# Re-dividing on-chip buffer slots between the large and half-size pools, and shortening the run of blocks that use the seven-product first layer

A Trainium2 kernel in Tile, reviewed for correctness before it was run.

## The reference

~~~python
import numpy as np
import jax
import jax.numpy as jnp
def _softmax(x, axis=-1):
    return jax.nn.softmax(x, axis=axis)
def _gelu(x):
    return jax.nn.gelu(x, approximate=True)
def _silu(x):
    return jax.nn.silu(x)
def _sigmoid(x):
    return jax.nn.sigmoid(x)
def _layernorm(x, axis=-1, eps=1e-05):
    m = jnp.mean(x, axis=axis, keepdims=True)
    v = jnp.var(x, axis=axis, keepdims=True)
    return (x - m) / jnp.sqrt(v + eps)
def _scatter_add(tgt, idx, src, axis=0):
    return tgt.at[idx].add(src)
def _segment_sum(src, seg, n):
    return jax.ops.segment_sum(src, seg, n)
kernel_name = 'mk_adaln_ffn_d1_seqx_r4_644fcb'
def setup_inputs(seed: int=0):
    np.random.seed(seed)
    _w = jnp.asarray
    def _rec_inputs():
        import jax
        import jax.numpy as jnp
        _rk = jax.random.key(seed)
        x = -7.109e-05 + 0.9999 * jax.random.normal(jax.random.fold_in(_rk, 1), (128, 64, 512), jnp.float32)
        _lenS = 64 - jax.random.randint(jax.random.fold_in(_rk, 7), (128,), 0, max(1, 64 // 4) + 1, jnp.int32)
        _lenS2 = 64 - jax.random.randint(jax.random.fold_in(_rk, 8), (128,), 0, max(1, 64 // 4) + 1, jnp.int32)
        itok_B_1_198 = jax.random.randint(jax.random.fold_in(_rk, 11), (128,), 1, 199, jnp.int32)
        return (x, itok_B_1_198)
    x, itok_B_1_198 = _rec_inputs()
    def _L0_cond_setup():
        import jax, jax.numpy as jnp
        import numpy as np
        B, C, T = (128, 64, 512)
        S, D = (200, 64)
        key = jax.random.key(seed)
        k1, k2, k3 = jax.random.split(key, 3)
        x = jax.random.normal(k1, (B, C, T), dtype=jnp.float32)
        conditions = jax.random.randint(k2, (B,), 0, S, dtype=jnp.int64)
        weights = jax.random.normal(k3, (S, C, D), dtype=jnp.float32) / jnp.sqrt(jnp.float32(C))
        return {'x': x, 'conditions': conditions, 'weights': weights}
    _L0_cond_all = _L0_cond_setup()
    _L0_cond_in = {k: v for k, v in _L0_cond_all.items() if k in ('weights',)}
    del _L0_cond_all
    def _L0_ffn_setup():
        import jax, jax.numpy as jnp
        import numpy as np
        THRESHOLD = 0.05
        ACT_BITS = 4
        QMAX = 2 ** (ACT_BITS - 1) - 1
        EPS = 1e-08
        def ternarize(W, threshold):
            absW = jnp.abs(W)
            delta = threshold * jnp.max(absW)
            mask = absW > delta
            n = jnp.maximum(jnp.sum(mask), 1)
            alpha = jnp.sum(jnp.where(mask, absW, 0.0)) / n
            Wt = alpha * jnp.sign(W) * mask
            return W + jax.lax.stop_gradient(Wt - W)
        def ternary_linear(x, W, b, threshold=THRESHOLD):
            Wq = ternarize(W, threshold)
            return jnp.einsum('bsd,hd->bsh', x, Wq) + b
        def fp4_activation(x):
            scale = jnp.max(jnp.abs(x)) / QMAX + EPS
            q = jnp.clip(jnp.round(x / scale), -QMAX, QMAX) * scale
            return x + jax.lax.stop_gradient(q - x)
        key = jax.random.key(seed)
        k1, k2, k3, k4, k5 = jax.random.split(key, 5)
        B, S, D, H = (2, 1024, 512, 2048)
        x = jax.random.normal(k1, (B, S, D), dtype=jnp.float32)
        W1 = jax.random.normal(k2, (H, D), dtype=jnp.float32) * (1.0 / np.sqrt(D))
        b1 = jax.random.normal(k3, (H,), dtype=jnp.float32) * 0.02
        W2 = jax.random.normal(k4, (D, H), dtype=jnp.float32) * (1.0 / np.sqrt(H))
        b2 = jax.random.normal(k5, (D,), dtype=jnp.float32) * 0.02
        return {'x': x, 'W1': W1, 'b1': b1, 'W2': W2, 'b2': b2}
    _L0_ffn_all = _L0_ffn_setup()
    _L0_ffn_in = {k: v for k, v in _L0_ffn_all.items() if k in ('W1', 'b1', 'W2', 'b2')}
    del _L0_ffn_all
    return {'x': x, 'itok_B_1_198': itok_B_1_198, 'L0_cond_weights': _L0_cond_in['weights'], 'L0_ffn_W1': _L0_ffn_in['W1'], 'L0_ffn_b1': _L0_ffn_in['b1'], 'L0_ffn_W2': _L0_ffn_in['W2'], 'L0_ffn_b2': _L0_ffn_in['b2']}
def reference(x, itok_B_1_198, L0_cond_weights, L0_ffn_W1, L0_ffn_b1, L0_ffn_W2, L0_ffn_b2):
    import jax
    import jax.numpy as jnp
    def _L0_cond_ref(x, conditions, weights):
        import jax, jax.numpy as jnp
        import numpy as np
        B, C, T = (128, 64, 512)
        S, D = (200, 64)
        w = weights[conditions]
        return jnp.einsum('bct,bcd->bdt', x, w)
    def _L0_ffn_ref(x, W1, b1, W2, b2):
        import jax, jax.numpy as jnp
        import numpy as np
        THRESHOLD = 0.05
        ACT_BITS = 4
        QMAX = 2 ** (ACT_BITS - 1) - 1
        EPS = 1e-08
        def ternarize(W, threshold):
            absW = jnp.abs(W)
            delta = threshold * jnp.max(absW)
            mask = absW > delta
            n = jnp.maximum(jnp.sum(mask), 1)
            alpha = jnp.sum(jnp.where(mask, absW, 0.0)) / n
            Wt = alpha * jnp.sign(W) * mask
            return W + jax.lax.stop_gradient(Wt - W)
        def ternary_linear(x, W, b, threshold=THRESHOLD):
            Wq = ternarize(W, threshold)
            return jnp.einsum('bsd,hd->bsh', x, Wq) + b
        def fp4_activation(x):
            scale = jnp.max(jnp.abs(x)) / QMAX + EPS
            q = jnp.clip(jnp.round(x / scale), -QMAX, QMAX) * scale
            return x + jax.lax.stop_gradient(q - x)
        h = ternary_linear(x, W1, b1)
        h = jax.nn.gelu(h, approximate=False)
        y = ternary_linear(h, W2, b2)
        return fp4_activation(y)
    x = x + _L0_ffn_ref(_L0_cond_ref(x, itok_B_1_198, L0_cond_weights), L0_ffn_W1, L0_ffn_b1, L0_ffn_W2, L0_ffn_b2)
    return x
_drawn_inputs = setup_inputs
def setup_inputs(seed=0):
    import zlib
    import numpy as np
    out = dict(_drawn_inputs(seed))
    spreads = {}
    factors = {}
    for name, (base, spread) in spreads.items():
        noise = np.random.default_rng([zlib.crc32(name.encode()), seed]).standard_normal(out[name].shape)
        drawn = base * np.exp(spread * noise) if base else spread * noise
        out[name] = jnp.asarray(drawn.astype(out[name].dtype))
    for name, factor in factors.items():
        out[name] = (out[name] * factor).astype(out[name].dtype)
    return out
~~~

## The kernel before

This version gave wrong values:

~~~text
output 0 (128, 64, 512): relative error 1.668e-01 (under 2e-2 is asked for); farthest at (31, 17, 55): 0.8737838864326477 for -1.3174426555633545
~~~

~~~python
from contextlib import ExitStack
import concourse.bass as bass
import concourse.tile as tile
from concourse import bass_isa, mybir
from concourse._compat import with_exitstack
from concourse.masks import make_identity
F32 = mybir.dt.float32
BF16 = mybir.dt.bfloat16
F32R = mybir.dt.float32r
F8 = mybir.dt.float8e4
I8 = mybir.dt.int8
I32 = mybir.dt.int32
AF = mybir.ActivationFunctionType
ALU = mybir.AluOpType
AX = mybir.AxisListType
PSUM = bass.MemoryType.PSUM
P = 128
THRESHOLD = 0.05
QMAX = 7.0
EPS = 1e-8
class InOrder:
    def __init__(self, tc, engine):
        self._tc, self._engine = tc, engine
    def __getattr__(self, name):
        make = getattr(self._engine, name)
        return lambda *args, **kw: self._tc.keep_in_program_order(make(*args, **kw))
@with_exitstack
def tile_cond_ternary_ffn(
    ctx: ExitStack,
    tc: tile.TileContext,
    x: bass.AP,
    conditions: bass.AP,
    weights: bass.AP,
    W1: bass.AP,
    b1: bass.AP,
    W2: bass.AP,
    b2: bass.AP,
    out: bass.AP,
):
    nc = tc.nc
    pe, act, dve, pool, sp = (
        InOrder(tc, e) for e in (nc.tensor, nc.scalar, nc.vector, nc.gpsimd, nc.sync)
    )
    B, C, T = x.shape
    S, _, D = weights.shape
    H = W1.shape[0]
    assert 2 * C == P and 2 * D == P and W1.shape[1] == T and C == D
    NT = T // P
    NH = H // P
    PAIRS = 4
    BLK = PAIRS * P
    NB = B // (2 * PAIRS)
    NG = 4
    GH = NH // NG
    WCH = GH * T
    LAG = 2
    SEVEN = range(2, 12)
    HALF = BLK // 2
    const = ctx.enter_context(tc.tile_pool(name="const", bufs=1))
    big = ctx.enter_context(tc.tile_pool(name="big", bufs=20))
    gather = ctx.enter_context(tc.tile_pool(name="gather", bufs=PAIRS))
    half = ctx.enter_context(tc.tile_pool(name="half", bufs=10))
    ps_c = ctx.enter_context(tc.tile_pool(name="ps_c", bufs=2, space=PSUM))
    ps_h = ctx.enter_context(tc.tile_pool(name="ps_h", bufs=2, space=PSUM))
    ps_y = ctx.enter_context(tc.tile_pool(name="ps_y", bufs=1, space=PSUM))
    x_blk = x.rearrange("(n j p) c t -> n (p c) j t", j=PAIRS, p=2)
    out_blk = out.rearrange("(n j p) c t -> n (p c) j t", j=PAIRS, p=2)
    def pair_of_pairs(h):
        return slice(h * PAIRS // 2, (h + 1) * PAIRS // 2)
    def load_x(n):
        xt = big.tile([P, PAIRS, T], F32, tag="big", name=f"xt_{n}")
        for h in range(2):
            js = pair_of_pairs(h)
            sp.dma_start(out=xt[:, js, :], in_=x_blk[n][:, js, :])
        return [xt[:, pair_of_pairs(h), :] for h in range(2)]
    def half_x(n, h):
        xt = half.tile([P, PAIRS // 2, T], F32, tag="half", name=f"xt_{n}_{h}")
        sp.dma_start(out=xt, in_=x_blk[n][:, pair_of_pairs(h), :])
        return xt
    def split_x(n):
        return [half_x(n, h) for h in range(2)]
    first = big.tile([P, 5, max(B, P)], F32, tag="big", name="first")
    cond_i = first[:, 0, :B].bitcast(I32)
    sp.dma_start(out=cond_i, in_=conditions.partition_broadcast(P))
    nat1, nat2 = [], []
    for g in range(NG):
        w = big.tile([P, GH, T], F32, tag="big", name=f"nat1_{g}")
        rows1 = W1[g * GH * P : (g + 1) * GH * P, :].rearrange("(k p) t -> p k t", p=P)
        for ks in [slice(0, GH)] if g < NG - 1 else [slice(0, GH // 2), slice(GH // 2, GH)]:
            sp.dma_start(out=w[:, ks, :], in_=rows1[:, ks, :])
        nat1.append(w)
    x_next = load_x(0)
    b1n = first[:NH, 4, :P]
    sp.dma_start(out=b1n, in_=b1.rearrange("(k p) -> k p", p=P))
    for g in range(NG):
        w = big.tile([P, NT, GH * P], F32, tag="big", name=f"nat2_{g}")
        sp.dma_start(
            out=w,
            in_=W2[:, g * GH * P : (g + 1) * GH * P].rearrange("(i p) h -> p i h", p=P),
        )
        nat2.append(w)
    b2b = const.tile([P, T], F32)
    sp.dma_start(out=b2b, in_=b2.partition_broadcast(P))
    ident_b = const.tile([P, P], BF16)
    make_identity(nc, ident_b)
    ident_f = const.tile([P, P], F32)
    make_identity(nc, ident_f)
    ones_b = const.tile([P, P], BF16)
    pool.memset(ones_b, 1.0)
    ones_f = const.tile([P, P], F32)
    pool.memset(ones_f, 1.0)
    chan = const.tile([P, 1], I32)
    for h in range(2):
        pool.iota(chan[h * C : (h + 1) * C, :], pattern=[[0, 1]], base=0, channel_multiplier=1)
    chan_f = const.tile([P, 1], F32)
    dve.tensor_copy(chan_f, chan)
    rows = const.tile([P, B // 2], I32)
    cond_f = first[:, 1, :B]
    dve.tensor_copy(cond_f, cond_i)
    wrap = first[:, 2, :B]
    dve.tensor_scalar(wrap, cond_f, 0.0, float(S), ALU.is_lt, ALU.mult)
    dve.tensor_tensor(cond_f, cond_f, wrap, ALU.add)
    dve.tensor_scalar(cond_f, cond_f, 0.0, float(S - 1), ALU.max, ALU.min)
    cond_2 = cond_f.rearrange("p (j two) -> p j two", two=2)
    def half_of(h):
        return slice(h * C, (h + 1) * C)
    for h in range(2):
        dve.tensor_scalar(
            rows[half_of(h), :],
            cond_2[half_of(h), :, h],
            float(C),
            chan_f[half_of(h), :],
            ALU.mult,
            ALU.add,
        )
    table = weights.rearrange("s c d -> (s c) d")
    diag = const.tile([P, PAIRS, P], F32)
    pool.memset(diag, 0.0)
    def fetch(n, j):
        pair = n * PAIRS + j
        wg = gather.tile([P, D], F32, tag="wg", name=f"wg_{pair}")
        pool.indirect_dma_start(
            out=wg[:, :],
            out_offset=None,
            in_=table,
            in_offset=bass.IndirectOffsetOnAxis(ap=rows[:, pair : pair + 1], axis=0),
        )
        return wg
    def place(j, wg):
        for h in range(2):
            pool.tensor_copy(diag[half_of(h), j, h * D : (h + 1) * D], wg[half_of(h), :])
    def parts(n):
        return [big.tile([P, NT, BLK], F32R, tag="big", name=f"x{k}_{n}") for k in range(2)]
    def split(src, hi, lo, engine=dve):
        act.copy(hi, src)
        engine.tensor_tensor(lo, src, hi, ALU.subtract)
    def mix(xt, j, pc):
        for c in range(NT):
            pe.matmul(
                out=pc[:, c, :],
                lhsT=xt[j // 2][:, j % 2, c * P : (c + 1) * P],
                rhs=diag[:, j, :],
                start=True,
                stop=True,
            )
    def condition(n, j, xt, two):
        pc = ps_c.tile([P, NT, P], F32, tag="pc", name=f"pc_{n}_{j}")
        mix(xt, j, pc)
        split(pc, *(t[:, :, j * P : (j + 1) * P] for t in two))
    w1t = big.tile([P, NH, NT, P], F8, tag="big", name="w1t")
    w1t_f = w1t.rearrange("p h c k -> p h (c k)")
    w2t = big.tile([P, NH, T], F8, tag="big", name="w2t")
    def spread(top1, out, wide_top):
        dve.tensor_copy(wide_top, top1.to_broadcast([P, P]))
        tops = ps_c.tile([P, P], F32, tag="pc", name=f"tops_{out.name}")
        pe.transpose(tops, wide_top, ident_f)
        return tops
    def thresholds(w, top, room):
        top1 = const.tile([P, 1], F32, name=f"top1_{w}")
        dve.tensor_reduce(top1, top, AX.X, ALU.max)
        delta = const.tile([P, 1], F32, name=f"delta_{w}")
        tops = spread(top1, delta, room)
        yield
        dve.tensor_reduce(delta, tops, AX.X, ALU.max)
        dve.tensor_scalar(delta, delta, THRESHOLD, None, ALU.mult)
        minus = const.tile([P, 1], F32, name=f"minus_{w}")
        dve.tensor_scalar(minus, delta, -1.0, None, ALU.mult)
        yield delta, minus
    def alpha_of(w, sums, count):
        dve.tensor_scalar(count, count, 1.0, None, ALU.max)
        dve.reciprocal(count, count)
        alpha = const.tile([P, 1], F32, name=f"alpha_{w}")
        dve.tensor_tensor(alpha, sums, count, ALU.mult)
        return alpha
    def turn(dst, src, name):
        pt = ps_c.tile([P, len(src), NT, P], BF16, tag="pc", name=f"pt_{name}")
        for i, tiles in enumerate(src):
            for c, t in enumerate(tiles):
                pe.transpose(pt[:, i, c, :], t, ident_b)
        return lambda engine, dst=dst, i=slice(0, len(src)): (
            engine.copy(dst, pt[:, i], saturate=False)
            if engine is act
            else engine.tensor_copy(dst, pt[:, i], saturate=False)
        )
    def turn1(g, i, sign):
        hc = g * GH + 2 * i
        return turn(
            w1t[:, hc : hc + 2],
            [
                [sign[:, (2 * i + k) * T + c * P :][:, :P] for c in range(NT)]
                for k in range(2)
            ],
            f"1_{g}_{i}",
        )
    def turn2(g, i, sign):
        hc = g * GH + 2 * i
        return turn(
            w2t[:, hc : hc + 2].rearrange("p k (c d) -> p k c d", c=NT),
            [
                [sign[:, c * GH * P + (2 * i + k) * P :][:, :P] for c in range(NT)]
                for k in range(2)
            ],
            f"2_{g}_{i}",
        )
    def flat(w):
        return w.rearrange("p a b -> p (a b)")
    signs = [big.tile([P, 2, WCH], BF16, tag="big", name=f"signs_{i}") for i in range(2)]
    junk = big.tile([P, 2, WCH], BF16, tag="big", name="junk")
    above, above_last = junk[:, 0, :], junk[:, 1, :]
    top_1 = const.tile([P, NG + 1], F32)
    sums1 = const.tile([P, NG], F32)
    def sign1(g):
        act.activation(signs[g // 2][:, g % 2, :], flat(nat1[g]), AF.Sign)
    def abs1(g):
        if g == NG - 1:
            mags.append(big.tile([P, GH, T], F32, tag="big", name="mag"))
        else:
            mags.append(nat1[g])
        act.activation(flat(mags[g]), flat(nat1[g]), AF.Abs)
    mags = []
    idle = ps_h.tile([P, T], F32, tag="ph", name="idle")
    pool.memset(above[:, :T], 1.0)
    for _ in range(64):
        pe.matmul(out=idle, lhsT=ones_b, rhs=above[:, :T], start=True, stop=True)
    def largest1(i, w):
        dve.tensor_reduce(
            top_1[:, i : i + 1], flat(w), AX.X, ALU.max, apply_absolute_value=True
        )
    for g in range(NG - 1):
        largest1(g, nat1[g])
        sign1(g)
        abs1(g)
    for h in range(2):
        largest1(NG - 1 + h, nat1[NG - 1][:, h * GH // 2 : (h + 1) * GH // 2, :])
    fetched = [fetch(0, j) for j in range(PAIRS)]
    for j in range(PAIRS):
        place(j, fetched[j])
    fetched = [fetch(1, j) for j in range(PAIRS)]
    two_next = parts(0)
    pcs = []
    def mix0(j):
        pc = ps_y.tile([P, NT, P], F32, tag=f"py{j}", name=f"pc_0_{j}")
        mix(x_next, j, pc)
        pcs.append(pc)
    def hi0(j):
        act.copy(two_next[0][:, :, j * P : (j + 1) * P], pcs[j])
    def lo0(j):
        part = slice(j * P, (j + 1) * P)
        dve.tensor_tensor(
            two_next[1][:, :, part], pcs[j], two_next[0][:, :, part], ALU.subtract
        )
    find = thresholds("w1", top_1, first[:, 3, :P])
    next(find)
    delta1, minus1 = next(find)
    mix0(0)
    mix0(1)
    hi0(0)
    hi0(1)
    tern1 = {}
    def mask1(g):
        both = big.tile([P, 2, WCH], BF16, tag="big", name=f"tern1_{g}")
        dve.tensor_scalar(both[:, 0, :], flat(mags[g]), delta1, None, ALU.is_gt)
        tern1[g] = both
    def signed1(g):
        both = tern1[g]
        dve.tensor_tensor(
            both[:, 1, :], both[:, 0, :], signs[g // 2][:, g % 2, :], ALU.mult
        )
        return both[:, 1, :]
    def count1(g, number, first, final):
        for i in range(WCH // T):
            pe.matmul(
                out=number,
                lhsT=ones_b,
                rhs=tern1[g][:, 0, i * T : (i + 1) * T],
                start=(first and i == 0),
                stop=(final and i == WCH // T - 1),
            )
    def above1(g):
        act.activation(
            above, flat(mags[g]), AF.Relu, bias=minus1, accum_out=sums1[:, g : g + 1]
        )
    mask1(0)
    signed1(0)
    lo0(0)
    lo0(1)
    mix0(2)
    turned = turn1(0, 0, tern1[0][:, 1, :])
    mix0(3)
    pb = ps_c.tile([P, NH], F32, tag="pc", name="pb")
    pe.transpose(pb, b1n, ident_f[:NH, :NH])
    b1t = const.tile([P, NH], F32)
    wf1 = [half.tile([P, 2, NT, P], F32R, tag="half", name=f"wf1_{i}") for i in range(2)]
    w1f = [wf1[i // 2][:, i % 2] for i in range(4)]
    turned(act, w1f[0], 0)
    hi0(2)
    hi0(3)
    turned(act)
    sign1(3)
    lo0(2)
    lo0(3)
    dve.tensor_copy(b1t, pb)
    cond = {0: two_next}
    hidden = {}
    wide1 = {(0, 0): w1f[0]}
    wide2 = {}
    ypsum = {}
    ys = []
    ymax = const.tile([P, NB + 1, PAIRS], F32)
    alpha = {}
    def widen1(n, hc):
        w = w1f[hc % 4] if n == 0 else w1f[hc % 2]
        pool.tensor_copy(w, w1t[:, hc])
        wide1[n, hc] = w
    def widen2(n, hc):
        if n == 0 and hc < NH - LAG:
            w = w2f[hc % 4]
        elif n == NB - 1 and hc == NH - 1:
            w = flat(w1f[0])
        else:
            w = w2f[hc % 2]
        pool.tensor_copy(w, w2t[:, hc])
        wide2[n, hc] = w
    def layer1(n, hc, ph, pieces=1):
        w = wide1.pop((n, hc))
        for i in range(pieces):
            part = slice(i * BLK // pieces, (i + 1) * BLK // pieces)
            for c in range(NT):
                for k in range(2):
                    pe.matmul(
                        out=ph[:, part],
                        lhsT=w[:, c, :],
                        rhs=cond[n][k][:, c, part],
                        start=(c == 0 and k == 0),
                        stop=(c == NT - 1 and k == 1),
                    )
    def bend(n, hc, ph, two, hf, engine=dve):
        act.activation(hf, ph, AF.Gelu, bias=b1t[:, hc : hc + 1], scale=alpha[1])
        if engine is None:
            act.copy(two[0], hf)
            open_low[n, hc] = lambda: dve.tensor_tensor(two[1], hf, two[0], ALU.subtract)
        else:
            split(hf, *two, engine)
        hidden[n, hc] = two
    open_low = {}
    def low(n, hc):
        open_low.pop((n, hc), lambda: None)()
    def layer2(n, hc, js=range(PAIRS)):
        two = hidden[n, hc]
        w = wide2[n, hc]
        if n not in ypsum:
            ypsum[n] = [
                ps_y.tile([P, T], F32, tag=f"py{j}", name=f"py{j}_{n}") for j in range(PAIRS)
            ]
        for j in js:
            for k in range(2):
                pe.matmul(
                    out=ypsum[n][j],
                    lhsT=two[k][:, j * P : (j + 1) * P],
                    rhs=w,
                    start=(hc == 0 and k == 0),
                    stop=(hc == NH - 1 and k == 1),
                )
    def result(n, j):
        if j == 0:
            ys.append(big.tile([P, PAIRS, T], F32, tag="big", name=f"y{n}"))
        dve.scalar_tensor_tensor(
            ys[n][:, j, :], ypsum[n][j], alpha[2], b2b, ALU.mult, ALU.add
        )
    def largest(n, j):
        dve.tensor_reduce(
            ymax[:, n, j : j + 1], ys[n][:, j, :], AX.X, ALU.max, apply_absolute_value=True
        )
    waiting = {}
    pairs0 = {}
    rings = [half.tile([P, 2, BLK], F32, tag="half", name=f"ring_{i}") for i in range(2)]
    ring = [rings[i // 2][:, i % 2, :] for i in range(4)]
    def early(hc):
        slot = (hc + 1) % 5
        if slot < 2:
            ph = ps_h.tile([P, BLK], F32, tag="ph", name=f"ph_0_{hc}")
        else:
            ph = ps_y.tile([P, BLK], F32, tag=f"py{slot - 2}", name=f"ph_0_{hc}")
        layer1(0, hc, ph, 2 if hc == 0 else 1)
        waiting[hc] = ph
    def early_bend(hc):
        if hc % 2 == 0:
            pairs0[hc // 2] = big.tile([P, 2, 2, BLK], F32R, tag="big", name=f"h_{hc}")
        h = pairs0[hc // 2]
        bend(
            0,
            hc,
            waiting.pop(hc),
            [h[:, hc % 2, k, :] for k in range(2)],
            ring[hc % 4],
            pool if hc % 2 == 0 and hc < 10 else dve,
        )
    def alpha_1():
        total = ps_c.tile([P, NG], F32, tag="pc", name="total1")
        pe.matmul(out=total, lhsT=ones_f, rhs=sums1, start=True, stop=True)
        count = const.tile([P, 1], F32, name="count1")
        dve.tensor_reduce(count, number, AX.X, ALU.add)
        count_last = const.tile([P, 1], F32, name="count1_last")
        dve.tensor_reduce(count_last, number_last, AX.X, ALU.add)
        kept = const.tile([P, 1], F32, name="kept1")
        dve.tensor_reduce(kept, total, AX.X, ALU.add)
        dve.scalar_tensor_tensor(kept, count, delta1, kept, ALU.mult, ALU.add)
        dve.tensor_tensor(count, count, count_last, ALU.add)
        alpha[1] = alpha_of("w1", kept, count)
    top_2 = const.tile([P, NG], F32)
    delta = []
    signs2 = {}
    sums2 = const.tile([P, 2, NG], F32)
    def largest2(g):
        dve.tensor_reduce(
            top_2[:, g : g + 1], flat(nat2[g]), AX.X, ALU.max, apply_absolute_value=True
        )
    def signed2(g):
        delta2, minus2 = delta
        both = big.tile([P, 2, WCH], BF16, tag="big", name=f"tern2_{g}")
        signs2[g] = both
        dve.tensor_scalar(both[:, 0, :], flat(nat2[g]), minus2, None, ALU.is_lt)
        yield
        dve.scalar_tensor_tensor(
            both[:, 1, :], flat(nat2[g]), delta2, both[:, 0, :], ALU.is_gt, ALU.subtract
        )
        yield
    def sum2(g):
        both = signs2[g]
        act.activation(
            both[:, 0, :], both[:, 1, :], AF.Square, accum_out=sums2[:, 1, g : g + 1]
        )
        dve.tensor_tensor_reduce(
            out=flat(nat2[g]),
            in0=flat(nat2[g]),
            in1=both[:, 1, :],
            scale=1.0,
            scalar=0.0,
            op0=ALU.mult,
            op1=ALU.add,
            accum_out=sums2[:, 0, g : g + 1],
        )
    def alpha_2():
        total = ps_c.tile([P, 2, NG], F32, tag="pc", name="total2")
        pe.matmul(
            out=total.rearrange("p a g -> p (a g)"),
            lhsT=ones_f,
            rhs=sums2.rearrange("p a g -> p (a g)"),
            start=True,
            stop=True,
        )
        both = const.tile([P, 2], F32, name="both2")
        dve.tensor_reduce(both, total, AX.X, ALU.add)
        alpha[2] = alpha_of("w2", both[:, 0:1], both[:, 1:2])
    widen1(0, 1)
    early(0)
    mask1(1)
    turned = turn1(0, 1, tern1[0][:, 1, :])
    turned(act)
    widen1(0, 2)
    number = ps_y.tile([P, T], F32, tag="py3", name="number")
    count1(0, number, True, False)
    signed1(1)
    abs1(3)
    mask1(2)
    above1(0)
    above1(1)
    early(1)
    turned = turn1(1, 0, tern1[1][:, 1, :])
    count1(1, number, False, False)
    widen1(0, 3)
    mask1(3)
    turned(act)
    above1(2)
    early(2)
    widen1(0, 4)
    dve.tensor_tensor_reduce(
        out=above_last,
        in0=flat(mags[3]),
        in1=tern1[3][:, 0, :],
        scale=1.0,
        scalar=0.0,
        op0=ALU.mult,
        op1=ALU.add,
        accum_out=sums1[:, 3:4],
    )
    turned = turn1(1, 1, tern1[1][:, 1, :])
    count1(2, number, False, True)
    number_last = ps_c.tile([P, T], F32, tag="pc", name="number_last")
    count1(3, number_last, True, True)
    early(3)
    turned(dve)
    widen1(0, 5)
    for j in range(PAIRS):
        place(j, fetched[j])
    alpha_1()
    signed1(2)
    early(4)
    largest2(0)
    early_bend(0)
    x_next = load_x(1)
    two_next = parts(1)
    wf2 = [half.tile([P, 2, T], F32R, tag="half", name=f"wf2_{i}") for i in range(2)]
    w2f = [wf2[i // 2][:, i % 2, :] for i in range(4)]
    find = thresholds("w2", top_2, above.bitcast(F32)[:, :P])
    made = {}
    puts = {}
    def put(key):
        puts.pop(key)(act)
    def ahead(hc):
        if hc in (6, 7):
            puts[hc] = turn1(2, hc - 6, tern1[2][:, 1, :])
        if hc in (10, 11):
            puts[hc] = turn1(3, hc - 10, tern1[3][:, 1, :])
        if hc == 14:
            puts["2a"] = turn2(0, 0, signs2[0][:, 1, :])
        if hc == 15:
            puts["2b"] = turn2(0, 1, signs2[0][:, 1, :])
    def behind(hc):
        if hc in (6, 8, 10, 11):
            put({8: 7}.get(hc, hc))
        if hc in (5, 6, 8):
            largest2({5: 1, 6: 2, 8: 3}[hc])
        if hc == 7:
            signed1(3)
        if hc == 10:
            next(find)
            delta.extend(next(find))
            made[0] = signed2(0)
            next(made[0])
        if hc == 11:
            next(made[0])
        if hc == 14:
            put("2a")
        if hc == 15:
            widen2(0, 0)
    for hc in range(5, NH):
        ahead(hc)
        early(hc)
        if hc + 1 < NH:
            widen1(0, hc + 1)
        early_bend(hc - 4)
        behind(hc)
    widen2(0, 1)
    early_bend(NH - 4)
    early_bend(NH - 3)
    put("2b")
    made[1] = signed2(1)
    next(made[1])
    early_bend(NH - 2)
    next(made[1])
    early_bend(NH - 1)
    for hc in range(NH - LAG):
        if hc + 2 < NH - LAG:
            widen2(0, hc + 2)
        layer2(0, hc)
        g, i = divmod(hc, GH)
        if g + 1 < NG and i in (1, 2):
            turn2(g + 1, i - 1, signs2[g + 1][:, 1, :])(act)
        if g + 2 < NG:
            if i == 0:
                made[g + 2] = signed2(g + 2)
            if i in (0, 2):
                next(made[g + 2])
        if hc in (1, 3, 5, 7):
            condition(1, hc // 2, x_next, two_next)
        if 8 <= hc < 8 + NG:
            sum2(hc - 8)
    cond[1] = two_next
    x_next, two_next, fetched = [], [], []
    hf = ring
    widen1(1, 0)
    widen2(0, NH - LAG)
    w1p = w1t_f.rearrange("p (k two) m -> p k two m", two=2)
    a11, a12 = w1p[:, :, 0, : 2 * P], w1p[:, :, 0, 2 * P :]
    a21, a22 = w1p[:, :, 1, : 2 * P], w1p[:, :, 1, 2 * P :]
    extra = {}
    def combine():
        w1s = big.tile([P, NH // 2, 4, 2 * P], F8, tag="big", name="w1s")
        extra["w1s"] = w1s
        s1, s2, s4, s3 = (w1s[:, :, i, :] for i in range(4))
        for out, in0, in1, op in (
            (s1, a21, a22, ALU.add),
            (s2, s1, a11, ALU.subtract),
            (s4, a12, s2, ALU.subtract),
            (s3, a11, a21, ALU.subtract),
        ):
            dve.tensor_tensor(out, in0, in1, op, saturate=False)
            yield
    def groups(k):
        w1s = extra["w1s"]
        return (
            ((0, 0, T, w1t_f[:, 2 * k]),),
            ((1, 0, T // 2, w1s[:, k, 0]), (1, T // 2, T, w1t_f[:, 2 * k + 1, T // 2 :])),
            ((2, 0, T, flat(w1s[:, k, 1:3])),),
            ((3, 0, T // 2, w1s[:, k, 3]),),
        )
    def widen7(k, g):
        for i, lo, hi, src in groups(k)[g]:
            pool.tensor_copy(flat(w1f[i])[:, lo:hi], src)
    def parts7(n):
        return (
            big.tile([P, 2, NT, HALF], F32R, tag="big", name=f"xb_{n}"),
            [big.tile([P, 4, 2, HALF], F32R, tag="big", name=f"xt{k}_{n}") for k in range(2)],
            half.tile([P, 2, 2, HALF], F32R, tag="half", name=f"xl_{n}"),
        )
    def condition7(n, j, xt, two):
        xb, xts, xl = two
        cols = slice(j * C, (j + 1) * C)
        pc = ps_c.tile([P, NT, P], F32, tag="pc", name=f"pc_{n}_{j}")
        mix(xt, j, pc)
        act.copy(xb[:, 0, :, cols], pc[:, :, :C])
        act.copy(xl[:, 0, :, cols], pc[:, 2:, C:])
        t, b12 = extra["t"], extra["b12"]
        act.copy(b12, pc[:, :2, C:])
        dve.tensor_tensor(t[:, 0], b12, pc[:, :2, :C], ALU.subtract)
        dve.tensor_tensor(t[:, 2], pc[:, 2:, C:], b12, ALU.subtract)
        dve.tensor_tensor(t[:, 1], pc[:, 2:, C:], t[:, 0], ALU.subtract)
        dve.tensor_tensor(t[:, 3], pc[:, 2:, :C], t[:, 1], ALU.subtract)
        dve.tensor_tensor(xb[:, 1, :, cols], pc[:, :, :C], xb[:, 0, :, cols], ALU.subtract)
        dve.tensor_tensor(xl[:, 1, :, cols], pc[:, 2:, C:], xl[:, 0, :, cols], ALU.subtract)
        t8 = t.rearrange("p a c d -> p (a c) d")
        hi, lo = (x.rearrange("p a c d -> p (a c) d")[:, :, cols] for x in xts)
        act.copy(hi, t8)
        dve.tensor_tensor(lo, t8, hi, ALU.subtract)
    def product(out, w, b, first):
        for c in range(2):
            for k in range(2):
                pe.matmul(
                    out=out,
                    lhsT=w[:, c, :],
                    rhs=b[k][:, c, :],
                    start=(first and c == 0 and k == 0),
                    stop=(c == 1 and k == 1),
                    skip_group_check=True,
                )
    def seven(n, k, behind, second):
        xb, xts, xl = cond[n]
        b11, b21 = [xb[:, i, :2] for i in range(2)], [xb[:, i, 2:] for i in range(2)]
        b22 = [xl[:, i] for i in range(2)]
        t1, t2, t3, t4 = ([x[:, q] for x in xts] for q in range(4))
        x, y = extra["xy"] if k % 2 == 0 else extra["xy"][::-1]
        x, y = x[:, :HALF], y[:, :HALF]
        z = extra["z"]
        p4, p5 = z[:, :HALF], z[:, HALF:]
        def tokens(t):
            return t.rearrange("p (j h d) -> p h j d", j=PAIRS, h=2)
        def turned(t):
            return t.rearrange("p (j d) -> p j d", j=PAIRS)
        def bend7(i, h):
            two = half.tile([P, 2, BLK], F32R, tag="half", name=f"h_{n}_{2 * k + i}")
            bend(n, 2 * k + i, h, [two[:, q, :] for q in range(2)], h, None)
        ha, hb = hf[0], hf[1]
        ha_2, hb_2 = tokens(ha), tokens(hb)
        behind(0)
        product(x, w1f[0][:, :2], b11, True)
        act.copy(ha_2[:, 0], turned(x))
        product(y, w1f[0][:, 2:], b21, True)
        behind(1)
        dve.tensor_tensor(ha_2[:, 0], turned(y), ha_2[:, 0], ALU.add)
        product(p5, w1f[1][:, :2], t1, True)
        product(p4, w1f[1][:, 2:], t4, False)
        behind(2)
        act.copy(hb_2, z.rearrange("p (h j d) -> p h j d", h=2, j=PAIRS))
        second(0)
        product(x, w1f[2][:, :2], t2, False)
        act.copy(ha_2[:, 1], turned(x))
        second(1)
        second(2)
        product(p5, w1f[2][:, 2:], b22, False)
        dve.tensor_tensor(ha_2[:, 1], turned(p5), ha_2[:, 1], ALU.add)
        bend7(0, ha)
        behind(3)
        second(3)
        second(4)
        product(x, w1f[3][:, :2], t3, False)
        dve.tensor_tensor(
            hb_2, turned(x).unsqueeze(1).to_broadcast([P, 2, PAIRS, C]), hb_2, ALU.add
        )
        low(n, 2 * k)
        behind(4)
        for i in range(5, 8):
            second(i)
        return lambda: bend7(1, hb)
    steps = [(n, hc) for n in range(NB) for hc in range(NH)]
    again = []
    dying = [flat(t).bitcast(F32).rearrange("p (j t) -> p j t", j=PAIRS) for t in (w1t_f, w2t)]
    def lend(t, n, hc):
        if n == NB - 1 and hc % (NH // PAIRS) == NH // PAIRS - 1:
            j = hc // (NH // PAIRS)
            sp.dma_start(out=dying[t][:, j, :], in_=x_blk[3 + t][:, j, :])
    def eight(s):
        n, hc = steps[s]
        if s + 1 < len(steps):
            ahead = steps[s + 1]
            if ahead[0] not in SEVEN:
                widen1(*ahead)
                lend(0, *ahead)
            else:
                for g in (2, 3, 0):
                    widen7(0, g)
        widen2(*steps[s + 1 - LAG])
        lend(1, *steps[s + 1 - LAG])
        if n + 1 < NB:
            if hc == 0:
                x_next.append(load_x(n + 1) if n + 1 < NB - 1 else split_x(n + 1))
                two_next.append(parts7(n + 1) if n + 1 in SEVEN else parts(n + 1))
            if 2 <= hc < 2 + PAIRS:
                fetched.append(fetch(n + 1, hc - 2))
            if 7 <= hc < 7 + PAIRS:
                place(hc - 7, fetched[hc - 7 - PAIRS])
        if n == NB - 1 and hc == 0:
            again.append(load_x(0))
        if n == NB - 1 and hc in (1, 2):
            again.append(split_x(hc))
        ph = ps_h.tile([P, BLK], F32, tag="ph", name=f"ph_{n}_{hc}")
        layer1(n, hc, ph)
        two = half.tile([P, 2, BLK], F32R, tag="half", name=f"h_{n}_{hc}")
        bend(n, hc, ph, [two[:, k, :] for k in range(2)], hf[hc % 2])
        if s + 1 < len(steps) and steps[s + 1][0] in SEVEN and n not in SEVEN:
            widen7(0, 1)
        if n + 1 < NB and 8 <= hc < 8 + PAIRS:
            (condition7 if n + 1 in SEVEN else condition)(n + 1, hc - 8, x_next[-1], two_next[-1])
            cond[n + 1] = two_next[-1]
        if hc == LAG:
            for j in range(PAIRS):
                largest(n - 1, j)
        if n + 1 == SEVEN[0]:
            if hc == 2:
                mixed = half.tile([P, 2, BLK], F32, tag="half", name="mixed")
                extra["t"] = mixed[:, 0].rearrange("p (a c d) -> p a c d", a=4, c=2)
                extra["b12"] = mixed[:, 1, : 2 * C].rearrange("p (c d) -> p c d", c=2)
                extra["making"] = combine()
            if hc in (3, 4, 5, 6):
                next(extra["making"])
        if s == len(steps) - 1:
            return
        if s == NH + 1:
            alpha_2()
        layer2(*steps[s - LAG])
        if steps[s - LAG][1] == NH - 1:
            for j in range(PAIRS):
                result(n - 1, j)
    def pair(n, k, finish):
        s = n * NH + 2 * k
        ahead = (k + 1) % (NH // 2)
        leaves = ahead == 0 and n + 1 not in SEVEN
        before = steps[s - 2], steps[s - 1]
        def second(i):
            layer2(*before[i // PAIRS], [i % PAIRS])
            if before[1][1] == NH - 1 and i >= PAIRS:
                result(n - 1, i - PAIRS)
        def behind(i):
            if i == 0:
                finish()
                widen2(*before[1])
                if k == 0:
                    x_next.append(load_x(n + 1))
                    two_next.append(parts7(n + 1) if n + 1 in SEVEN else parts(n + 1))
            if i == 1:
                low(*before[1])
                if leaves:
                    widen1(n + 1, 0)
                else:
                    widen7(ahead, 0)
            if i == 2:
                if not leaves:
                    widen7(ahead, 1)
                if k in (0, 1):
                    for j in (2 * k, 2 * k + 1):
                        fetched.append(fetch(n + 1, j))
                if k in (2, 3):
                    for j in (2 * k - 4, 2 * k - 3):
                        place(j, fetched[j - PAIRS])
            if i == 3:
                widen2(*steps[s])
                if not leaves:
                    widen7(ahead, 2)
            if i == 4:
                if not leaves:
                    widen7(ahead, 3)
                if 3 <= k < 3 + PAIRS:
                    make = condition7 if n + 1 in SEVEN else condition
                    make(n + 1, k - 3, x_next[-1], two_next[-1])
                    cond[n + 1] = two_next[-1]
                if k in (1, 2):
                    for j in (2 * k - 2, 2 * k - 1):
                        largest(n - 1, j)
        return seven(n, k, behind, second)
    s = NH
    finish = None
    while s < len(steps):
        n, hc = steps[s]
        if n in SEVEN:
            if s == SEVEN[0] * NH:
                extra["xy"] = [ps_h.tile([P, BLK], F32, tag="ph", name=f"xy_{i}") for i in range(2)]
                extra["z"] = ps_c.tile([P, BLK], F32, tag="pc", name="z")
            finish = pair(n, hc // 2, finish or (lambda: None))
            s += 2
        else:
            if finish is not None:
                finish()
                low(*steps[s - 1])
                finish = None
            eight(s)
            s += 1
    n = NB - 1
    widen2(n, NH - 1)
    lend(1, n, NH - 1)
    again += [[t[:, pair_of_pairs(h), :] for h in range(2)] for t in dying]
    for _ in range(2):
        again.append(load_x(len(again)))
    dve.tensor_reduce(
        ymax[:, NB, 0:1], ymax[:, : NB - 1].rearrange("p n j -> p (n j)"), AX.X, ALU.max
    )
    for j in range(PAIRS):
        for hc in range(NH - 1 - LAG, NH):
            layer2(n, hc, [j])
        y = ypsum[n][j]
        dve.scalar_tensor_tensor(y, y, alpha[2], b2b, ALU.mult, ALU.add)
        dve.tensor_reduce(
            ymax[:, n, j : j + 1], y, AX.X, ALU.max, apply_absolute_value=True
        )
    ymax1 = const.tile([P, 1], F32)
    dve.tensor_reduce(
        ymax1, ymax.rearrange("p n j -> p (n j)")[:, n * PAIRS : NB * PAIRS + 1], AX.X, ALU.max
    )
    scale = const.tile([P, 1], F32, name="scale")
    tops = spread(ymax1, scale, diag[:, 0, :])
    dve.tensor_reduce(scale, tops, AX.X, ALU.max)
    dve.tensor_scalar(scale, scale, 1.0 / QMAX, EPS, ALU.mult, ALU.add)
    inverse = const.tile([P, 1], F32)
    dve.reciprocal(inverse, scale)
    xs = again + [split_x(len(again) + i) for i in range(3)]
    quant = flat(diag).bitcast(I8).rearrange("p (k t) -> p k t", k=PAIRS)
    AHEAD = len(xs)
    for n in range(NB):
        while len(xs) < min(AHEAD + 3 * n // 2, NB):
            xs.append(load_x(len(xs)))
        for h in range(2):
            q = quant[:, h * PAIRS // 2 : (h + 1) * PAIRS // 2, :]
            if n < NB - 1:
                y = res = ys[n][:, pair_of_pairs(h), :]
                act.activation(flat(q), flat(y), AF.Identity, scale=inverse)
                dve.scalar_tensor_tensor(
                    flat(y), flat(q), scale, flat(xs[n][h]), ALU.mult, ALU.add
                )
            else:
                res = xs[n][h]
                for k in range(PAIRS // 2):
                    y = ypsum[n][h * PAIRS // 2 + k]
                    act.activation(q[:, k, :], y, AF.Identity, scale=inverse)
                    dve.scalar_tensor_tensor(
                        res[:, k, :], q[:, k, :], scale, res[:, k, :], ALU.mult, ALU.add
                    )
            pool.dma_start(out=out_blk[n][:, pair_of_pairs(h), :], in_=res)
_INS = [
    "x",
    "itok_B_1_198",
    "L0_cond_weights",
    "L0_ffn_W1",
    "L0_ffn_b1",
    "L0_ffn_W2",
    "L0_ffn_b2",
]
def kernel(**inputs):
    import numpy as np
    import concourse.bacc as bacc
    from concourse.bass_utils import run_bass_kernel_spmd
    nc = bacc.Bacc("TRN2", target_bir_lowering=False, num_devices=1)
    arrays, args = {}, []
    for name in _INS:
        a = np.ascontiguousarray(inputs[name])
        arrays[f"in_{name}"] = a
        args.append(
            nc.dram_tensor(
                f"in_{name}", a.shape, mybir.dt.from_np(a.dtype), kind="ExternalInput"
            ).ap()
        )
    shape = inputs["x"].shape
    args.append(nc.dram_tensor("out_0", shape, F32, kind="ExternalOutput").ap())
    with tile.TileContext(nc) as tc:
        tile_cond_ternary_ffn(tc, *args)
    r = run_bass_kernel_spmd(nc, [arrays], core_ids=[0])
    return r.results[0]["out_0"]
~~~

## The change

The kernel gathers per-sample weights, applies them to x, runs a ternary two-layer FFN with GELU, quantizes against the global maximum and adds the residual. A middle run of blocks computes the first layer with a Winograd seven-product scheme, while the other blocks use eight plain products. This revision gives the half-size pool two more slots so that hidden tiles can run further ahead, and pays for them with one large slot. It ends the seven-product run one block earlier so that its three-tile operands still fit.

~~~diff
--- before.py
+++ after.py
@@ -53,14 +53,14 @@
     NG = 4
     GH = NH // NG
     WCH = GH * T
     LAG = 2
-    SEVEN = range(2, 12)
+    SEVEN = range(2, 11)
     HALF = BLK // 2
     const = ctx.enter_context(tc.tile_pool(name="const", bufs=1))
-    big = ctx.enter_context(tc.tile_pool(name="big", bufs=20))
+    big = ctx.enter_context(tc.tile_pool(name="big", bufs=19))
     gather = ctx.enter_context(tc.tile_pool(name="gather", bufs=PAIRS))
-    half = ctx.enter_context(tc.tile_pool(name="half", bufs=10))
+    half = ctx.enter_context(tc.tile_pool(name="half", bufs=12))
     ps_c = ctx.enter_context(tc.tile_pool(name="ps_c", bufs=2, space=PSUM))
     ps_h = ctx.enter_context(tc.tile_pool(name="ps_h", bufs=2, space=PSUM))
     ps_y = ctx.enter_context(tc.tile_pool(name="ps_y", bufs=1, space=PSUM))
     x_blk = x.rearrange("(n j p) c t -> n (p c) j t", j=PAIRS, p=2)
~~~

## The check

The check is the build for the chip, then a run in the instruction-level simulator with its race detector on. The run must end, and the outputs must be finite and agree with the reference within bounds. The ways it can end:

A. it passes
B. a data race: two accesses to the same memory (SBUF, PSUM or DRAM) that nothing orders, a PSUM bank conflict among them
C. a semaphore race: a wait that different increments can meet, or an increment or clear that is not ordered with a wait and can change what the wait sees
D. deadlock or hang: instructions wait on each other for ever, whether the build finds the cycle, the simulator stops, or the run times out
E. NaN or inf turns up in an output or on the way
F. wrong values: finite, but they differ from the reference by more than the check allows
G. a read of memory that was never written or still holds another tile's data, or an access out of bounds
H. the build refuses the kernel: no space, an operand or instruction that the hardware rules do not allow, or a check of the builder such as low-precision accumulation
I. the chip stops the program with an error

## The review, before the run

**Space.** A `big` slot is 8 KiB per partition and a `half` slot is 4 KiB. 20·8+10·4 and 19·8+12·4 both give 200 KiB, so SBUF is no fuller than in the version that ran. PSUM is 2+2+4 = 8 banks, unchanged.

**Live `big` tiles, the riskiest place.** Every `ys[n]` lives until the final quantization. `w1t` and `w2t` live to the end, because `lend` loads x into their bytes.

- Inside `SEVEN`, block n holds `w1t`, `w2t`, `w1s`, n results, three operand tiles, one x and the next block's operands. Block 9 needs 3+9+3+1+3 = 19. Block 10, whose successor is plain, needs 3+10+3+1+2 = 19. The new bound fits here.
- Block 12 needs 2+12+2+1+2 = 19, which fits.
- Block 13 needs `w1t` and `w2t` (2), `ys[0..12]` (13), `cond[13]` (2), x of block 14 (1, since `load_x(n + 1) if n + 1 < NB - 1` still uses `big`) and `parts(14)` (2). That is **20 against 19**.
- Block 14 needs 2+14+2+2 = **20**, even though its x goes to `half`.

Shortening `SEVEN` does nothing for blocks 13 and 14, which were already plain.

**Is block 13 only a stall?**
1. Before hc=8, 18 slots are held: two weights, 13 results (`ys[12]` is first written at hc=1), two of `cond[13]` and one x.
2. At hc=8, `condition(14, 0)` runs `split`. `act.copy(hi, src)` takes slot 19. `engine.tensor_tensor(lo, src, hi, ALU.subtract)` makes the first write of the second part and finds no slot.
3. VectorE is wrapped in `InOrder`, so nothing behind that instruction may pass it.
4. x of block 14 frees a slot only after `mix(14, 3)` at hc=11. `cond[13]` frees one only after `layer1(13, 15)`.
5. `ps_c` has `bufs=2`. `pc_14_0` cannot be released until the blocked subtraction reads it, so `mix` for j=2, at hc=10, cannot get its bank.
6. TensorE is in program order too, so it stops there and reaches neither `mix(14, 3)` nor `layer1(13, 15)`.

VectorE waits for TensorE and TensorE waits for VectorE. With 20 slots the same count fits exactly, which is why the previous version ran. Block 14 would close a similar cycle through `cond[14]`. In block 15 the extra `load_x(0)` merely waits on the sync queue, because no compute depends on it.

**Half pool.** In `SEVEN` it holds `rings[0]`, two `wf1`, `wf2[0]`, `mixed` and two `xl`, which is 7. Five slots are left for hidden tiles instead of three, so this is safe.

**Winograd algebra.** S1–S4, T1–T3 and the negated T4 combine to the four right quadrants. The `z` bank is opened by the start on `p5`. `p4` then writes with `start=False` over cleared bits, as the Trainium skill's "PSUM — Partial Sum Buffer" page allows for disjoint columns. This is safe.

**Boundary at block 11.** `leaves` calls `widen1(11, 0)`. `finish()` and `low` run before `eight`, whose `layer2(*steps[s - LAG])` picks up (10,14). This is safe.

**A value fault that remains.** In `seven`, `behind(3)` runs `widen2(*steps[s])` before `second(3)`. Chunks 2k and 2k−2 both map to `w2f[0]`, so the j=3 matmuls of the older chunk read the newer weights. The recorded worst point, batch 31, is block 3, j=3, p=1. Half the hidden sum is wrong for a quarter of ten blocks, which predicts about 0.17 relative error, close to the reported 0.1668. The diff leaves this alone. Nine blocks would still give about 0.158, so wrong values would follow if the build completed.

**Ordering.** The scheduler derives waits from tile accesses, and the diff adds no raw semaphore.

The least trust belongs to `bufs=19` against blocks 13 and 14.

A 1%, B 1%, C 0%, D 89%, E 0%, F 6%, G 1%, H 2%, I 0%.

Forecast: D.

## The result

The version deadlocked.

~~~text
DeadlockException: Deadlock detected!
Tile x1_14_7937 (needed by I-8174, InstTensorTensor from kernel.py::26) is waiting for a slot of tag 'big' of pool 'big' (bufs=19); all of that tag's slots are held by w1t_129, w2t_130, x0_13_7498, x0_14_7936, x1_13_7499, xt_14_7933, y0_1009, y10_7106, y11_7544, y12_7982, y1_1508, y2_2136, y3_2764, y4_3392, y5_4020, y6_4648, y7_5276, y8_5904, y9_6530.
Tile pc_14_2_8232 (needed by I-8233, InstMatmult from kernel.py::26) is waiting for a slot of tag 'pc' of pool 'ps_c' (bufs=2); all of that tag's slots are held by pc_14_0_8168, pc_14_1_8200.
If the tiles on a line above must be live at the same time, raise bufs= for their tag or give some of them another tag.
  line 902, in kernel: with tile.TileContext(nc) as tc:
~~~

## The repair

A later version passed the same check. Against the failing version:

~~~diff
--- before.py
+++ after.py
@@ -54,12 +54,12 @@
     GH = NH // NG
     WCH = GH * T
     LAG = 2
-    SEVEN = range(2, 11)
+    SEVEN = range(2, 12)
     HALF = BLK // 2
     const = ctx.enter_context(tc.tile_pool(name="const", bufs=1))
-    big = ctx.enter_context(tc.tile_pool(name="big", bufs=19))
+    big = ctx.enter_context(tc.tile_pool(name="big", bufs=20))
     gather = ctx.enter_context(tc.tile_pool(name="gather", bufs=PAIRS))
-    half = ctx.enter_context(tc.tile_pool(name="half", bufs=12))
+    half = ctx.enter_context(tc.tile_pool(name="half", bufs=10))
     ps_c = ctx.enter_context(tc.tile_pool(name="ps_c", bufs=2, space=PSUM))
     ps_h = ctx.enter_context(tc.tile_pool(name="ps_h", bufs=2, space=PSUM))
     ps_y = ctx.enter_context(tc.tile_pool(name="ps_y", bufs=1, space=PSUM))
@@ -689,9 +689,9 @@
         second(2)
         product(p5, w1f[2][:, 2:], b22, False)
         dve.tensor_tensor(ha_2[:, 1], turned(p5), ha_2[:, 1], ALU.add)
+        second(3)
         bend7(0, ha)
         behind(3)
-        second(3)
         second(4)
         product(x, w1f[3][:, :2], t3, False)
         dve.tensor_tensor(
~~~

## Which parts matter

Each of these was run through the same check:

- only the part of the repair at lines 57 to 62 (from `SEVEN = range(2, 11)`) of the failing version: gave wrong values ("output 0 (128, 64, 512): relative error 1.668e-01 (under 2e-2 is asked for); farthest at (31, 17, 55): 0.8737838864326477 for -1.3174426555633545")
- only the part of the repair at lines 692 to 694 (from `bend7(0, ha)`) of the failing version: deadlocked, as before

## Why

The line that causes the deadlock is `big = ctx.enter_context(tc.tile_pool(name="big", bufs=19))`. Block 13 needs 20 `big` tiles alive at once.

**Code order in block 13.** At `hc == 0`, `eight` calls `load_x(14)`, so `xt_14` takes a slot. At `hc == 1`, `layer2(*steps[s - LAG])` finishes chunk (12, 15), and `result(12, 0)` first writes `y12`. From then on 18 slots are held:
- `w1t` and `w2t` (2);
- `y0` to `y12` (13);
- `x0_13` and `x1_13` (2);
- `xt_14` (1).

At `hc == 8`, `condition(14, 0)` runs `mix`, which fills `pc_14_0`, and then `split`. In `split`, `act.copy(hi, src)` first writes `x0_14`, the 19th tile. Next, `engine.tensor_tensor(lo, src, hi, ALU.subtract)` would first write `x1_14`, the 20th. These 19 holders and this waiter are the ones the tool lists.

**Why no slot comes back.** All the releases lie later in the code; `x0_14` is still to be read by the blocked subtraction, and for the other 18:
- the results and the tiles `w1t` and `w2t`, into whose bytes `lend` loads x, are read after the block loop;
- the last read of `xt_14` is in `mix(14, 3)`, at `hc == 11`;
- the last reads of `x0_13` and `x1_13` are in `layer1(13, 15)`.

At `hc == 9`, `condition(14, 1)` fills `pc_14_1`, the second and last `pc` slot. At `hc == 10`, `condition(14, 2)` needs a third. `pc_14_0` cannot be released, because the blocked subtraction is still to read it.

`InOrder` keeps both engines in program order, so VectorE cannot pass its subtraction and TensorE cannot pass `mix(14, 2)`. VectorE waits for a `big` slot whose earliest release needs later TensorE work, and TensorE waits for a `pc` slot whose release needs the blocked VectorE. These are the two lines of the message.

**Later blocks, by the same count (not run).** Block 14 also needs 2+14+2+2 = 20. Block 15 needs 20 once `y14` is written, because `load_x(0)` takes a slot before it: 2+15+2+1.

**What removes it.** The runs of parts decide. With only the pool section of the repair the deadlock is gone and wrong values appear. With only the move of `second(3)` the kernel still deadlocks.

The section's three lines were run together. By the count, `bufs=20` is the cure, and a real one: the cycle had one tile too many for its slots. `SEVEN` does not change blocks 13 to 15, which are plain either way. Returning it to `range(2, 12)` needs the 20th slot too, since block 11 would hold 3+11+3+1+2 = 20. Returning `half` to 10 keeps the two pools at 200 KiB. With 12 they would take 208 KiB before `const` and `gather`, about all that the Trainium skill's SBUF page calls usable. Neither line was run alone.

**The second fault, which the change did not bring.** The pool section alone gives exactly the error of the version before, 1.668e-01 at (31, 17, 55). In `seven`, `behind(3)` calls `widen2(*steps[s])`, which rewrites `w2f[0]` with chunk 2k. `second(3)`, the next call, is the j=3 product of chunk 2k−2, whose `wide2` entry is that same tile. The tracked dependency makes the read follow the rewrite, so it gets the wrong weights and no race appears.

The repair moves `second(3)` ahead of `bend7(0, ha)` and `behind(3)`. The part that matters is being ahead of `behind(3)`; whether the place relative to `bend7` matters was not run. The repair's passing run needed this move as well as the pool section.

**Not settled:** whether `bufs=20` builds with `SEVEN = range(2, 11)` kept, and what error nine seven-product blocks would give. Neither was run.

## On a chip

No program reaches a chip, because the build raises `DeadlockException` when the `TileContext` closes. Were such waits issued anyway, the kernel would hang: the Trainium skill's "Debugging Trainium Hangs" page lists an unsatisfiable set of dependencies as a cause of hangs. The wrong weights behind the relative error of 1.668e-01 follow from the code's own order, so a chip running that order would read them too.

## The review in hindsight

The review was right. The deciding step was counting live `big` tiles block by block past the end of `SEVEN`, which gave 20 against 19 in block 13. It did not stop at the shortage. It asked whether the missing slot was only a stall, and closed the cycle through `ps_c` with `bufs=2` and the in-order engines. The tool named the same waiter, the same blocked `pc_14_2` and the same holders.

It also found the inherited value fault in `behind(3)` against `second(3)`, and placed it behind the deadlock. The runs of parts bear that out. Its figure of 0.158 for nine blocks was not run.

One side remark is wrong by the code: "In block 15 the extra `load_x(0)` merely waits on the sync queue". `again.append(load_x(0))` stands at `hc == 0`, before `result(14, 0)` first writes `y14` at `hc == 1`. With two weight tiles, 14 results and the two tiles of `cond[15]` held, the load takes slot 19 and `y14` is the one left waiting, on VectorE. The build stopped at block 13, so this was not run and did not affect the forecast.

## What to carry to other kernels

When a change takes slots from a pool, count the live tiles of that tag at every trip to the end of the loop, above all where results pile up until a final pass. Here the peak lay in blocks that the shortened `SEVEN` range never touched. When the count is over by one, ask which instruction frees the next slot and whether an in-order engine must first pass work that depends on the waiter. A build that stops on a deadlock says nothing about values: with the slots restored, the earlier wrong-value fault was still there.
